# A change to a kernel

A Trainium2 kernel in raw Bass. Each change is traced through the code before it is run; then its result is given, and at the end why.

## The kernel

This version passes the check below. Parts that the changes do not touch are left out, as marked.

~~~python
import math
from contextlib import ExitStack
import concourse.bass as bass
from concourse import mybir
F32 = mybir.dt.float32
F32R = mybir.dt.float32r
BF16 = mybir.dt.bfloat16
I32 = mybir.dt.int32
U32 = mybir.dt.uint32
ALU = mybir.AluOpType
ACT = mybir.ActivationFunctionType
AX = mybir.AxisListType
P = 128
# ... lines 14 to 18 left out
        self.eng, self.sem, self.n = eng, sem, 0
# ... lines 20 to 26 left out
def wait(eng, sem, value):
    if not isinstance(value, int) or value > 0:
        eng.wait_ge(sem, value)
# ... lines 30 to 42 left out
def attend_latents(nc, g, io):
    NB, S, D, KC = g.NB, g.S, g.D, g.KC
    N = 2 * S
    NC = N // P
    DH = 64
    PAIRS, GROUPS = 8, 4
    INNER = PAIRS * P
    QSCALE = 1.0 / DH ** 0.5
    with ExitStack() as ctx:
        def sb(name, shape, dt=F32):
            return ctx.enter_context(nc.sbuf_tensor(name, shape, dt))
        def psum(name, shape):
            return ctx.enter_context(nc.psum_tensor(name, shape, F32))
        def sem(name):
            return ctx.enter_context(nc.semaphore(name))
        ctx_in, lat, xn = sb("a_ctx_in", [P, 2, D]), sb("a_lat", [P, 2, D]), sb("a_xn", [P, 4, D])
# ... lines 59 to 66 left out
        w_h, w_l = sb("a_w_h", [P, 3, KC, INNER], F32R), sb("a_w_l", [P, 3, KC, INNER], F32R)
# ... lines 68 to 86 left out
        normed, inputs_turned, filled = sem("a_normed"), sem("a_inputs_turned"), sem("a_filled")
# ... lines 88 to 94 left out
        y_done, added = sem("a_y_done"), sem("a_added")
# ... lines 96 to 105 left out
        with nc.Block() as block:
            @block.sync
            def _(sp):
# ... lines 109 to 113 left out
                def load_piece(i):
                    wait(sp, w_ready, i - 1)
                    if i < PIECES:
                        part = raw[i % 2][:, :].rearrange("p (w c n) -> p w c n", w=3, c=KC)
# ... lines 118 to 142 left out
            def _(pool):
# ... lines 144 to 150 left out
                def split_piece(i):
                    pool.wait_ge(w_in[i % 2], 16 * sum(3 if n < PIECES else 1 for n in range(i % 2, i + 1, 2)))
                    if i < PIECES:
                        full_w = raw[i % 2][:, :].rearrange("p (w n) -> p w n", w=3 * KC)
                        high, low = (w[:, :, :, :].rearrange("p w c n -> p (w c) n")[:, :, 2 * P * i:2 * P * (i + 1)]
                                     for w in (w_h, w_l))
                    else:
                        full_w = raw[i % 2][:, 0:PAIRS * D // 2].rearrange("p (r n) -> p r n", r=PAIRS // 2)
                        rows = slice((i - PIECES) * PAIRS // 2, (i - PIECES + 1) * PAIRS // 2)
                        high, low = out_h[:, rows, :], out_l[:, rows, :]
# ... lines 161 to 187 left out
            def _(pe):
                def threefold(out, pairs):
                    passes = [(s, m) for (sh, sl), (mh, ml) in pairs for s, m in ((sh, mh), (sh, ml), (sl, mh))]
# ... lines 191 to 233 left out
                def attend(b, r):
# ... lines 235 to 242 left out
                    for c in range(NC):
                        for h in range(2):
                            at = r % 2 * P + h * DH
# ... lines 246 to 253 left out
                def project_out(b):
                    pe.wait_ge(w_ready, PIECES + OUT_PIECES)
                    pe.wait_ge(ol_set, PAIRS * (b + 1))
                    for t in range(2):
                        at = slice(t * P, (t + 1) * P)
# ... lines 259 to 399 left out
            def _(dve):
# ... lines 401 to 457 left out
                def fill(b, kc):
                    dve.wait_ge(inputs_turned, KC * b + kc + 1)
                    wait(dve, kvl_set, KC * (b - 1) + kc + 1)
                    for which in range(2):
                        at = slice(which * S, (which + 1) * S)
# ... lines 463 to 498 left out
                def add(b):
                    dve.wait_ge(y_done, b + 1)
                    rows = g.x[:, bass.ds(2 * b, 2), :]
                    dve.tensor_tensor(rows, rows, q_p[:, :].rearrange("p (t d) -> p t d", t=2), ALU.add).then_inc(added, 1)
# ... lines 503 to 545 left out
class Norm:
    def __init__(self, ctx, nc, g, name):
        def sb(what, shape, dt):
            return [ctx.enter_context(nc.sbuf_tensor(f"{name}_{what}{i}", shape, dt)) for i in range(2)]
        def sem(what):
            return ctx.enter_context(nc.semaphore(f"{name}_{what}"))
        self.g = g
        NT = g.NT
        def of_tiles(what, shape):
            return ctx.enter_context(nc.sbuf_tensor(f"{name}_{what}", shape, F32))
        self.stats, self.mv = of_tiles("stats", [P, NT, 6]), of_tiles("mv", [P, NT, 2])
        self.std, self.rstd, self.tmp = of_tiles("std", [P, NT]), of_tiles("rstd", [P, NT]), of_tiles("tmp", [P, NT])
        self.xn = sb("xn", [P, 2, g.D], F32)
        self.full = sb("full", [P, g.KC, g.S], F32)
        self.have_var, self.have_std, self.normed = sem("have_var"), sem("have_std"), sem("normed")
        self.turned, self.filled = sem("turned"), sem("filled")
        self.high, self.low, self.chain = sem("high"), sem("low"), sem("chain")
# ... lines 563 to 575 left out
    def apply(self, dve, b, par):
        wait(dve, self.turned, b - 1)
# ... lines 578 to 581 left out
        ins.then_inc(self.normed, 1)
    def turn(self, pe, b, par):
        pe.wait_ge(self.normed, b + 1)
# ... lines 585 to 589 left out
        ins.then_inc(self.turned, 1)
    def fill(self, dve, b, par):
        dve.wait_ge(self.turned, b + 1)
        dve.tensor_copy(self.full[par][:, :, :], self.ps[par][:, :, :]).then_inc(self.filled, 1)
    def take_high(self, act, b, par):
        act.wait_ge(self.filled, b + 1)
        act.activation(self.g.xT_h[:, :, bass.ds(b * self.g.S, self.g.S)], self.full[par][:, :, :],
                       ACT.Copy).then_inc(self.high, 1)
    def take_low(self, pool, b, par):
        at = bass.ds(b * self.g.S, self.g.S)
        pool.wait_ge(self.high, b + 1)
        pool.tensor_tensor(self.g.xT_l[:, :, at], self.full[par][:, :, :], self.g.xT_h[:, :, at],
                           ALU.subtract).then_inc(self.low, 1)
def batches(eng, NB, step):
# ... lines 604 to 606 left out
    unrolled(eng, NB // 2, body)
def norm_and_route(nc, g, io):
    NB, KC, E = g.NB, g.KC, g.E
    with ExitStack() as ctx:
        def sem(name):
            return ctx.enter_context(nc.semaphore(name))
        router = ctx.enter_context(nc.sbuf_tensor("c_router", [P, KC, E], F32))
        logit_ps = [ctx.enter_context(nc.psum_tensor(f"c_logit{i}", [P, 2, E], F32)) for i in range(2)]
        r_in, logit_done, logit_set, kept = sem("c_r_in"), sem("c_logit_done"), sem("c_logit_set"), sem("c_kept")
        norm = Norm(ctx, nc, g, "c")
        with nc.Block() as block:
# ... lines 618 to 621 left out
            def _(pool):
                batches(pool, NB, lambda b, par, first, last: norm.take_low(pool, b, par))
            @block.scalar
            def _(act):
                def keep(b, par):
                    act.wait_ge(norm.normed, b + 1)
                    act.activation(g.xn[:, bass.ds(2 * b, 2), :], norm.xn[par][:, :, :], ACT.Copy).then_inc(kept, 1)
                def take_logits(b, par):
                    act.wait_ge(logit_done, b + 1)
# ... lines 631 to 640 stand in the diff
                take_logits(NB - 1, 1)
            @block.tensor
            def _(pe):
                def route(b, par):
                    pe.wait_ge(norm.filled, b + 1)
                    wait(pe, logit_set, b - 1)
                    for t in range(2):
                        for kc in range(KC):
                            ins = pe.matmul(logit_ps[par][:, t, :], norm.full[par][:, kc, t * P:(t + 1) * P],
                                            router[:, kc, :], start=(kc == 0), stop=(kc == KC - 1))
                    ins.then_inc(logit_done, 1)
                def step(b, par, first, last):
                    norm.turn(pe, b, par)
# ... lines 654 to 659 left out
            def _(dve):
                link = Chain(dve, norm.chain)
                def fill(b, par):
                    wait(dve, norm.low, b - 1)
                    wait(dve, logit_done, b - 1)
                    norm.fill(dve, b, par)
                def step(b, par, first, last):
                    wait(dve, kept, b - 1)
# ... lines 668 to 673 left out
def route_tokens(nc, g, io):
    NT, E, D, BLOCKS = g.NT, g.E, g.D, g.BLOCKS
    with ExitStack() as ctx:
        def sb(name, shape, dt=F32):
            return ctx.enter_context(nc.sbuf_tensor(name, shape, dt))
        def sem(name):
            return ctx.enter_context(nc.semaphore(name))
        top, score = sb("r_top", [P, NT]), sb("r_score", [P, NT])
        order, first = sb("r_order", [P, E]), sb("r_first", [P, NT])
# ... lines 683 to 774 left out
def run_experts(nc, g, io):
    D, KC, F, BLOCKS = g.D, g.KC, g.F, g.BLOCKS
    FC = F // P
    AHEAD = 4
    with ExitStack() as ctx:
        def sb(name, shape, dt=F32, n=2):
            return [ctx.enter_context(nc.sbuf_tensor(f"{name}{i}", shape, dt)) for i in range(n)]
        def psum(name, shape):
            return ctx.enter_context(nc.psum_tensor(name, shape, F32))
        def sem(name):
            return ctx.enter_context(nc.semaphore(name))
        rows, rowsT = sb("e_rows", [P, D], n=AHEAD), sb("e_rowsT", [P, KC, P])
        w_in, w_out = sb("e_w_in", [P, KC, 2 * F], n=AHEAD), sb("e_w_out", [P, FC, D], n=AHEAD)
        silu, hidden, hiddenT = sb("e_silu", [P, F]), sb("e_hidden", [P, F]), sb("e_hiddenT", [P, FC, P])
# ... lines 789 to 797 left out
        summed, result_set = sem("e_summed"), sem("e_result_set")
# ... lines 799 to 811 left out
        with nc.Block() as block:
# ... lines 813 to 832 left out
            def _(pe):
# ... lines 834 to 850 left out
                def down(j, q, i):
                    pe.wait_ge(hiddenT_set, j + 1)
                    pe.wait_ge(w_out_in[q], 16 * i + 16)
                    wait(pe, result_set, j)
                    for c in range(FC):
                        ins = pe.matmul(result_ps[:, :], hiddenT[q % 2][:, c, :], w_out[q][:, c, :],
                                        start=(c == 0), stop=(c == FC - 1))
                    ins.then_inc(summed, 1)
# ... lines 859 to 875 left out
            def _(act):
                def take_result(j, q, i):
                    act.wait_ge(summed, j + 1)
                    wait(act, stored[q % 2], 16 * ((AHEAD // 2) * i + q // 2))
                    act.activation(result[q % 2][:, :], result_ps[:, :], ACT.Copy).then_inc(result_set, 1)
# ... lines 881 to 889 left out
            def _(dve):
# ... lines 891 to 894 left out
                def set_hiddenT(j, q):
                    dve.wait_ge(hidden_turned, j + 1)
                    wait(dve, summed, j - 1)
                    dve.tensor_copy(hiddenT[q % 2][:, :, :], hiddenT_ps[:, :, :]).then_inc(hiddenT_set, 1)
                def step(j, q, i, first, last):
# ... lines 900 to 906 left out
                    dve.tensor_tensor(hidden[q % 2][:, :], up_ps[q % 2][:, :], silu[q % 2][:, :], ALU.mult).then_inc(hidden_set, 1)
# ... lines 908 to 910 left out
def shared_expert(nc, g, io):
    D, KC, F, NT = g.D, g.KC, g.F, g.NT
    FC = F // P
    N = 512
    TILES = N // P
    GROUPS = NT // TILES
    with ExitStack() as ctx:
        def sb(name, shape, dt=F32):
            return ctx.enter_context(nc.sbuf_tensor(name, shape, dt))
        def psum(name, shape):
            return ctx.enter_context(nc.psum_tensor(name, shape, F32))
        def sem(name):
            return ctx.enter_context(nc.semaphore(name))
        names = ("L0_ffn_w_gate_T", "L0_ffn_w_up_T", "L0_ffn_w_down_T")
        raw = [sb("s_raw_g", [P, KC, F]), sb("s_raw_u", [P, KC, F]), sb("s_raw_d", [P, FC, D])]
# ... lines 926 to 932 stand in the diff
        w_in, wh_set, wl_set = sem("s_w_in"), sem("s_wh_set"), sem("s_wl_set")
        gated, upped, silu_set, hidden_set = sem("s_gated"), sem("s_upped"), sem("s_silu_set"), sem("s_hidden_set")
        high, low, summed, added = sem("s_high"), sem("s_low"), sem("s_summed"), sem("s_added")
        gathered = sem("s_gathered")
        with nc.Block() as block:
            @block.sync
            def _(sp):
# ... lines 940 to 942 left out
            def _(act):
                act.wait_ge(w_in, 48)
                for i in range(3):
                    act.activation(w_h[i][:, :, :], raw[i][:, :, :], ACT.Copy).then_inc(wh_set, 1)
                def silu_of(s, n):
                    act.wait_ge(gated, n + 1)
                    wait(act, hidden_set, n - 1)
# ... lines 950 to 957 stand in the diff
                        high_of(s, FC * grp + s, grp)
            @block.gpsimd
            def _(pool):
                for t in range(g.NT):
                    pool.indirect_dma_start(g.xn[:, t, :], None, g.rows_out[:, :],
                                            bass.IndirectOffsetOnAxis(ap=g.row_of[:, t:t + 1], axis=0)
                                            ).then_inc(gathered, 16)
                pool.wait_ge(gathered, 16 * g.NT)
            @block.tensor
            def _(pe):
                def product(out, i, c, grp, done):
                    at = slice(grp * N, (grp + 1) * N)
                    passes = [(w, x, kc) for kc in range(KC)
                              for w, x in ((w_h, g.xT_h), (w_h, g.xT_l), (w_l, g.xT_h))]
                    for k, (w, x, kc) in enumerate(passes):
# ... lines 973 to 978 stand in the diff
                        n = FC * grp + c
# ... lines 980 to 1000 stand in the diff
                    for i in range(2):
                        rows = g.x[:, grp * TILES + 2 * i:grp * TILES + 2 * i + 2, :]
                        ins = dve.tensor_tensor(rows, rows, sum_ps[i][:, :, :], ALU.add)
                    ins.then_inc(added, 1)
                for i in range(3):
                    dve.wait_ge(wh_set, i + 1)
                    dve.tensor_tensor(w_l[i][:, :, :], raw[i][:, :, :], w_h[i][:, :, :], ALU.subtract).then_inc(wl_set, 1)
                for grp in range(GROUPS):
                    for c in range(FC):
                        n = FC * grp + c
                        dve.wait_ge(silu_set, n + 1)
                        dve.wait_ge(upped, n + 1)
                        wait(dve, low, n - 1)
# ... lines 1014 to 1020 stand in the diff
        def sem(name):
            return ctx.enter_context(nc.semaphore(name))
        raw = [ctx.enter_context(nc.sbuf_tensor(f"g_raw{i}", [P, g.KC, g.D], F32)) for i in range(3)]
        out_raw = ctx.enter_context(nc.sbuf_tensor("g_out_raw", [P, g.OUT_GROUPS, g.D], F32))
        loaded, zeroed, raw_set = sem("g_loaded"), sem("g_zeroed"), sem("g_raw_set")
        wh_set, wl_set = sem("g_wh_set"), sem("g_wl_set")
        splits = [(g.w_l[i], raw[i], g.w_h[i]) for i in range(3)] + [(g.out_l, out_raw, g.out_h)]
        LOADS = 3 + 4 + 4
        norm = Norm(ctx, nc, g, "g")
        with nc.Block() as block:
            @block.sync
            def _(sp):
                for i, name in enumerate(("Wq", "Wk", "Wv")):
# ... lines 1034 to 1043 left out
            def _(pool):
                pool.memset(out_raw[:, :, :], 0.0).then_inc(zeroed, 1)
                for n, (low, full, high) in enumerate(splits):
                    pool.wait_ge(wh_set, n + 1)
                    pool.tensor_tensor(low[:, :, :], full[:, :, :], high[:, :, :], ALU.subtract).then_inc(wl_set, 1)
                batches(pool, NB, lambda b, par, first, last: norm.take_low(pool, b, par))
            @block.scalar
            def _(act):
# ... lines 1052 to 1056 left out
                for _, full, high in splits:
                    act.activation(high[:, :, :], full[:, :, :], ACT.Copy).then_inc(wh_set, 1)
# ... lines 1059 to 1065 left out
            def _(dve):
                link = Chain(dve, norm.chain)
                def fill(b, par):
                    wait(dve, norm.low, b - 1)
# ... lines 1070 to 1076 left out
                dve.tensor_scalar(g.bias_q[:, :], g.bias_q[:, :], 1.0 / g.D ** 0.5, None, ALU.mult).then_inc(raw_set, 1)
# ... lines 1078 to 1081 left out
def attend_context(nc, g, io):
    NB, S, D, KC = g.NB, g.S, g.D, g.KC
    HEADS, DH = 16, 16
    PER = P // DH
    UNITS, GROUPS, PAD = 16, 4, 32
    with ExitStack() as ctx:
        def sb(name, shape, dt=F32):
            return ctx.enter_context(nc.sbuf_tensor(name, shape, dt))
        def psum(name, shape):
            return ctx.enter_context(nc.psum_tensor(name, shape, F32))
        def sem(name):
            return ctx.enter_context(nc.semaphore(name))
        w_h, w_l, out_h, out_l = g.w_h, g.w_l, g.out_h, g.out_l
# ... lines 1095 to 1120 left out
        scored, max_set, exp_set, turned = sem("h_scored"), sem("h_max_set"), sem("h_exp_set"), sem("h_turned")
# ... lines 1122 to 1124 left out
        y_done, added, biased = sem("h_y_done"), sem("h_added"), sem("h_biased")
        ctx_dram = io["ctx_T"].rearrange("(c p) t -> p c t", p=P)
        with nc.Block() as block:
# ... lines 1128 to 1259 left out
            def _(pe):
                def threefold(out, stationary, moving, kcs):
                    passes = [(s, m) for kc in kcs
# ... lines 1263 to 1275 left out
                def project_q(b):
                    at = bass.ds(b * S, S)
# ... lines 1278 to 1290 left out
                def score(b, par, u):
# ... lines 1292 to 1298 left out
                    at, heads = slice(half * P, (half + 1) * P), slice(2 * pair, 2 * pair + 2)
# ... lines 1300 to 1329 left out
                def project_out(b):
                    pe.wait_ge(ol_set, GROUPS * b + GROUPS)
                    wait(pe, added, b)
                    for t in range(2):
                        at = slice(t * P, (t + 1) * P)
# ... lines 1335 to 1365 left out
            def _(dve):
# ... lines 1367 to 1387 left out
                def invert(b, grp):
# ... lines 1389 to 1391 left out
                    dve.reciprocal(one_inverse[:, :, :], total[:, grp % 2, :, :]).then_inc(recip_set, 1)
                    dve.wait_ge(recip_set, n + 1)
                    dve.tensor_copy(inverse[grp % 2][:, :, :, :],
                                    one_inverse[:, :, :].unsqueeze(3).to_broadcast([P, 2, 4, PAD])).then_inc(inv_set, 1)
                def set_out(b, grp):
                    n = GROUPS * b + grp
                    dve.wait_ge(o_done, n + 1)
                    dve.tensor_copy(scale_T[:, grp % 2, :], out_p[:, 1, :]).then_inc(scaleT_set, 1)
                    dve.wait_ge(scaleT_set, n + 1)
                    wait(dve, ol_set, n - 1)
                    dve.tensor_tensor(o_full[grp % 2][:, :], out_p[:, 0, :], scale_T[:, grp % 2, :],
                                      ALU.mult).then_inc(o_set, 1)
                def add(b):
                    dve.wait_ge(y_done, b + 1)
                    dve.wait_ge(biased, b + 1)
                    rows = g.x[:, bass.ds(2 * b, 2), :]
                    dve.tensor_tensor(rows, rows, y_p[:, :, :], ALU.add).then_inc(added, 1)
# ... lines 1409 to 1440 left out
                add(NB - 1)
def norm_and_gate(nc, g, io):
    NB, S, KC, E = g.NB, g.S, g.KC, g.E2
    with ExitStack() as ctx:
        def sem(name):
            return ctx.enter_context(nc.semaphore(name))
        gate = ctx.enter_context(nc.sbuf_tensor("k_gate", [P, KC, E], F32))
        logit_ps = [ctx.enter_context(nc.psum_tensor(f"k_logit{i}", [P, 2, E], F32)) for i in range(2)]
        gate_in, logit_done, logit_set, kept = sem("k_gate_in"), sem("k_logit_done"), sem("k_logit_set"), sem("k_kept")
        norm = Norm(ctx, nc, g, "k")
        with nc.Block() as block:
            @block.sync
            def _(sp):
                sp.dma_start(gate[:, :, :], io["L1_ffn_gate_w_T"].rearrange("(c p) e -> p c e", p=P)).then_inc(gate_in, 16)
            @block.scalar
            def _(act):
                def take_logits(b, par):
                    act.wait_ge(logit_done, b + 1)
# ... lines 1459 to 1468 stand in the diff
            @block.tensor
            def _(pe):
                def route(b, par):
                    pe.wait_ge(norm.filled, b + 1)
                    wait(pe, logit_set, b - 1)
                    for t in range(2):
                        for kc in range(KC):
                            ins = pe.matmul(logit_ps[par][:, t, :], norm.full[par][:, kc, t * P:(t + 1) * P],
                                            gate[:, kc, :], start=(kc == 0), stop=(kc == KC - 1))
                    ins.then_inc(logit_done, 1)
                def step(b, par, first, last):
                    norm.turn(pe, b, par)
# ... lines 1481 to 1486 left out
            def _(dve):
                link = Chain(dve, norm.chain)
                def fill(b, par):
                    wait(dve, logit_done, b - 1)
                    norm.fill(dve, b, par)
                def step(b, par, first, last):
                    wait(dve, kept, b - 1)
                    norm.apply(dve, b, par)
# ... lines 1495 to 1516 left out
def choose_tokens(nc, g, io):
    NB, S, E, SLOTS = g.NB, g.S, g.E2, g.SLOTS
    ROWS = NB * E
    with ExitStack() as ctx:
        def sb(name, shape, dt=F32):
            return ctx.enter_context(nc.sbuf_tensor(name, shape, dt))
        def sem(name):
            return ctx.enter_context(nc.semaphore(name))
# ... lines 1525 to 1528 left out
        chosen, rank, none = sb("t_chosen", [ROWS, S]), sb("t_rank", [ROWS, S]), sb("t_none", [ROWS, S])
# ... lines 1530 to 1533 left out
        ready, turned = sem("t_ready"), sem("t_turned")
        ranked, returned, chain, none_set = sem("t_ranked"), sem("t_returned"), sem("t_chain"), sem("t_none_set")
        by_token = g.logits2[:, :, :, :].rearrange("p t b e -> p (t b) e")
        affinity = g.affinity[:, :, :].rearrange("p t (b e) -> p (t b) e", e=E)
        def along(ap):
            return ap.unsqueeze(2).to_broadcast([P, 2 * NB, E])
        with nc.Block() as block:
# ... lines 1541 to 1546 left out
            def _(pe):
                pe.wait_ge(ready, 1)
                for t in range(2):
                    ins = pe.transpose(rows_ps[:, t, :], g.affinity[:, t, :], g.ident[:, :])
                ins.then_inc(turned, 1)
# ... lines 1552 to 1556 left out
            def _(dve):
# ... lines 1558 to 1561 left out
                link(dve.tensor_reduce(total[:, :], by_token, AX.X, ALU.add))
                link(dve.reciprocal(inverse[:, :], total[:, :]))
                dve.tensor_tensor(affinity, by_token, along(inverse[:, :]), ALU.mult).then_inc(ready, 1)
                dve.wait_ge(turned, 1)
                link(dve.tensor_copy(work[0][:, :], rows_ps[:, :, :].rearrange("r t p -> r (t p)")))
                for i in range(SLOTS // 8):
                    link(dve.max(top[:, :], work[i % 2][:, :]))
                    link(dve.match_replace(work[1 - i % 2][:, :], top[:, :], work[i % 2][:, :], -1.0))
                link(dve.tensor_scalar(chosen[:, :], work[SLOTS // 8 % 2][:, :], 0.0, None, ALU.is_lt))
                dve.wait_ge(none_set, 2)
                link(dve.tensor_tensor_scan(rank[:, :], chosen[:, :], none[:, :], 0.0, ALU.add, ALU.add))
# ... lines 1573 to 1585 stand in the diff
        def sem(name):
            return ctx.enter_context(nc.semaphore(name))
        x_h = [ctx.enter_context(nc.sbuf_tensor(f"l_x_h{i}", [P, 2, D], F32R)) for i in range(2)]
# ... lines 1589 to 1595 stand in the diff
        with nc.Block() as block:
            @block.gpsimd
            def _(pool):
                def step(b, par, first, last):
# ... lines 1600 to 1605 stand in the diff
                def high_x(b, par):
                    wait(act, collected, b - 1)
                    act.activation(x_h[par][:, :, :], g.xn[:, bass.ds(2 * b, 2), :], ACT.Copy).then_inc(xh_set, 1)
                def step(b, par, first, last):
                    if last < 2:
                        high_x(b + 1, 1 - par)
                    act.wait_ge(collected, b + 1)
                    for kc in range(KC):
                        ins = act.activation(place_of(g.xin_h, kc, b), ps[par][kc][:, :, :], ACT.Copy)
                    ins.then_inc(high, 1)
                high_x(0, 0)
                batches(act, NB, step)
# ... lines 1618 to 1624 stand in the diff
                        passes = [(x, t) for t in range(2) for x in (x_h[par], x_l[par])]
                        for i, (x, t) in enumerate(passes):
                            ins = pe.matmul(ps[par][kc][:, :, :], x[:, t, kc * P:(kc + 1) * P], slots[par][:, t, :, :],
                                            start=(i == 0), stop=(i == len(passes) - 1))
                    ins.then_inc(collected, 1)
                batches(pe, NB, step)
            @block.vector
# ... lines 1632 to 1638 stand in the diff
                    dve.wait_ge(high, b + 1)
                    for kc in range(KC):
                        ins = dve.tensor_tensor(place_of(g.xin_l, kc, b), ps[par][kc][:, :, :],
                                                place_of(g.xin_h, kc, b), ALU.subtract)
                    ins.then_inc(low, 1)
                choose(0, 0)
                batches(dve, NB, step)
def run_choosing_experts(nc, g, io):
    NB, D, KC, E, SLOTS = g.NB, g.D, g.KC, g.E2, g.SLOTS
    CHUNKS = g.I // P
    N = NB * SLOTS
    TILES = N // P
    W = 2 * KC * P + D
    RAWS = 4
    with ExitStack() as ctx:
        def sb(name, shape, dt=F32):
            return ctx.enter_context(nc.sbuf_tensor(name, shape, dt))
        def sem(name):
            return ctx.enter_context(nc.semaphore(name))
        raw = [sb(f"n_raw{i}", [P, W]) for i in range(RAWS)]
        w_h, w_l = [sb(f"n_w_h{i}", [P, W], F32R) for i in range(RAWS)], [sb(f"n_w_l{i}", [P, W], F32R) for i in range(RAWS)]
        silu, hidden = [sb(f"n_silu{i}", [P, N]) for i in range(2)], [sb(f"n_hidden{i}", [P, N]) for i in range(2)]
        hid_h = [sb(f"n_hid_h{i}", [P, N], F32R) for i in range(2)]
        hid_l = [sb(f"n_hid_l{i}", [P, N], F32R) for i in range(2)]
        result = sb("n_result", [P, TILES, D])
        gate_ps = [ctx.enter_context(nc.psum_tensor(f"n_gate{i}", [P, N], F32)) for i in range(2)]
        up_ps = [ctx.enter_context(nc.psum_tensor(f"n_up{i}", [P, N], F32)) for i in range(2)]
        sum_ps = [ctx.enter_context(nc.psum_tensor(f"n_sum{i}", [P, D], F32)) for i in range(TILES)]
        raw_in = [sem(f"n_raw_in{i}") for i in range(RAWS)]
        wh_set, wl_set, gated, upped = sem("n_wh_set"), sem("n_wl_set"), sem("n_gated"), sem("n_upped")
        silu_set, hidden_set, high, low = sem("n_silu_set"), sem("n_hidden_set"), sem("n_high"), sem("n_low")
# ... lines 1670 to 1673 left out
        with nc.Block() as block:
            @block.sync
            def _(sp):
                def step(e, first, last):
                    for m in range(CHUNKS):
                        if not first or m >= RAWS:
                            sp.wait_ge(wl_set, CHUNKS * e + m - RAWS + 1)
# ... lines 1681 to 1684 left out
            def _(act):
                def high_w(e, m):
                    act.wait_ge(raw_in[m % RAWS], 16 * ((CHUNKS // RAWS) * e + m // RAWS + 1))
                    wait(act, downed, CHUNKS * e + m - RAWS + 1)
                    act.activation(w_h[m % RAWS][:, :], raw[m % RAWS][:, :], ACT.Copy).then_inc(wh_set, 1)
                def step(e, first, last):
                    for m in range(CHUNKS):
# ... lines 1692 to 1703 left out
                        act.activation(hid_h[m % 2][:, :], hidden[m % 2][:, :], ACT.Copy).then_inc(high, 1)
                high_w(0, 0)
                high_w(0, 1)
                unrolled(act, E, step)
            @block.gpsimd
            def _(pool):
                def step(e, first, last):
                    for m in range(CHUNKS):
                        c = CHUNKS * e + m
# ... lines 1713 to 1719 stand in the diff
                    for r in range(2):
                        pool.dma_start(store[r, :, bass.ds(e, 1), :, :].rearrange("s e q d -> s (e q) d"),
                                       result[r * SLOTS:(r + 1) * SLOTS, :, :]).then_inc(stored, 16)
                unrolled(pool, E, step)
                keep(E - 1)
                pool.wait_ge(stored, 32 * E)
            @block.tensor
            def _(pe):
                def product(out, e, m, at, done):
                    passes = [(w, x, kc) for kc in range(KC)
                              for w, x in ((w_h, g.xin_h), (w_h, g.xin_l), (w_l, g.xin_h))]
                    for i, (w, x, kc) in enumerate(passes):
                        ins = pe.matmul(out[:, :], w[m % RAWS][:, at + kc * P:at + (kc + 1) * P],
                                        x[:, kc, bass.ds(e, 1), :, :].rearrange("p e b s -> p (e b s)"),
                                        start=(i == 0), stop=(i == len(passes) - 1))
                    ins.then_inc(done, 1)
                def down(e, m):
                    pe.wait_ge(low, CHUNKS * e + m + 1)
                    if m == 0:
                        wait(pe, taken, e)
                    at = slice(2 * KC * P, W)
                    for t in range(TILES):
                        of = slice(t * P, (t + 1) * P)
                        passes = ((hid_h, w_h), (hid_h, w_l), (hid_l, w_h))
                        for i, (h, w) in enumerate(passes):
                            ins = pe.matmul(sum_ps[t][:, :], h[m % 2][:, of], w[m % RAWS][:, at],
                                            start=(m == 0 and i == 0), stop=(m == CHUNKS - 1 and i == len(passes) - 1))
                    ins.then_inc(downed, 1)
                def step(e, first, last):
                    for m in range(CHUNKS):
                        c = CHUNKS * e + m
                        pe.wait_ge(wl_set, c + 1)
# ... lines 1752 to 1760 left out
            def _(dve):
                def take(e):
                    dve.wait_ge(downed, CHUNKS * (e + 1))
                    wait(dve, stored, 32 * e)
                    for t in range(TILES):
                        ins = dve.tensor_copy(result[:, t, :], sum_ps[t][:, :])
                    ins.then_inc(taken, 1)
                def step(e, first, last):
                    for m in range(CHUNKS):
# ... lines 1770 to 1772 left out
                        if not first or m >= 2:
                            dve.wait_ge(low, c - 1)
                        dve.tensor_tensor(hidden[m % 2][:, :], up_ps[m % 2][:, :], silu[m % 2][:, :],
                                          ALU.mult).then_inc(hidden_set, 1)
                        dve.wait_ge(high, c + 1)
                        dve.tensor_tensor(hid_l[m % 2][:, :], hidden[m % 2][:, :], hid_h[m % 2][:, :],
                                          ALU.subtract).then_inc(low, 1)
# ... lines 1780 to 1782 left out
                take(E - 1)
def return_tokens(nc, g, io):
    NB, D, E, SLOTS = g.NB, g.D, g.E2, g.SLOTS
    PAIRS = E * SLOTS // P
    with ExitStack() as ctx:
        def sb(name, shape, dt=F32):
            return [ctx.enter_context(nc.sbuf_tensor(f"{name}{i}", shape, dt)) for i in range(2)]
# ... lines 1790 to 1801 stand in the diff
        def halves(eng, step):
            def body(i, first, last):
                step(2 * i, 0, first, 1 if last else 0, i)
                step(2 * i + 1, 1, False, 2 if last else 0, i)
            unrolled(eng, NB // 2, body)
        with nc.Block() as block:
            @block.sync
            def _(sp):
                def step(b, par, first, last):
                    wait(sp, yl_set, b - 1)
                    sp.dma_start(y[par][:, :, :], results[:, bass.ds(b, 1), :, :]).then_inc(y_in[par], 16)
                batches(sp, NB, step)
            @block.gpsimd
            def _(pool):
                def step(b, par, first, last):
                    pool.wait_ge(yh_set, b + 1)
                    pool.tensor_tensor(y_l[par][:, :, :], y[par][:, :, :], y_h[par][:, :, :], ALU.subtract).then_inc(yl_set, 1)
                    if not first:
                        store(b - 1)
                def store(b):
                    pool.wait_ge(added, b + 1)
                    pool.dma_start(out[:, bass.ds(b, 1), :, :], g.x[:, bass.ds(2 * b, 2), :]).then_inc(stored, 16)
# ... lines 1824 to 1827 left out
            def _(act):
                def high_y(b, par, i):
                    act.wait_ge(y_in[par], 16 * i + 16)
                    wait(act, summed, b - 1)
                    act.activation(y_h[par][:, :, :], y[par][:, :, :], ACT.Copy).then_inc(yh_set, 1)
                def high_gates(b, par):
                    act.wait_ge(turned, b + 1)
                    wait(act, summed, b - 1)
                    for t in range(2):
                        ins = act.activation(gate_h[par][:, t, :, :], turn_ps[par][t][:, :, :], ACT.Copy)
                    ins.then_inc(high, 1)
# ... lines 1839 to 1846 left out
            def _(pe):
                def turn(b, par):
                    pe.wait_ge(weighed, b + 1)
                    wait(pe, low, b - 1)
                    for t in range(2):
                        for c in range(PAIRS):
                            ins = pe.transpose(turn_ps[par][t][:, c, :], gates[par][:, t, 2 * c:2 * c + 2, :], g.ident[:, :])
                    ins.then_inc(turned, 1)
                def step(b, par, first, last):
                    pe.wait_ge(low, b + 1)
                    pe.wait_ge(yl_set, b + 1)
                    wait(pe, added, b - 1)
                    for t in range(2):
                        passes = [(s, m, c) for c in range(PAIRS)
                                  for s, m in ((gate_h, y_h), (gate_h, y_l), (gate_l, y_h))]
                        for i, (s, m, c) in enumerate(passes):
                            ins = pe.matmul(sum_ps[par][:, t, :], s[par][:, t, c, :], m[par][:, c, :],
                                            start=(i == 0), stop=(i == len(passes) - 1))
                    ins.then_inc(summed, 1)
                    if not last:
                        turn(b + 2, par)
                turn(0, 0)
                turn(1, 1)
                batches(pe, NB, step)
# ... lines 1871 to 1883 stand in the diff
                    for t in range(2):
                        ins = dve.tensor_tensor(gate_l[par][:, t, :, :], turn_ps[par][t][:, :, :],
                                                gate_h[par][:, t, :, :], ALU.subtract)
                    ins.then_inc(low, 1)
                def step(b, par, first, last):
                    if not last:
                        weigh(b + 2, par)
                    if last < 2:
                        take_low(b + 1, 1 - par)
                    dve.wait_ge(summed, b + 1)
                    rows = g.x[:, bass.ds(2 * b, 2), :]
                    dve.tensor_tensor(rows, rows, sum_ps[par][:, :, :], ALU.add).then_inc(added, 1)
# ... lines 1896 to 1901 left out
    runs = [[numbers[0], numbers[0]]]
# ... lines 1903 to 1912 left out
def program(nc, io):
# ... lines 1914 to 1916 left out
    g.E, _, two_f = io["L0_ffn_gate_up_proj"].shape
    g.F = two_f // 2
    g.BLOCKS = g.NT + g.E - 1
    g.E2, chunks = io["L1_ffn_w"].shape[:2]
    g.I, g.SLOTS = chunks * P, g.S // g.E2 * 2
# ... lines 1922 to 1924 left out
    with ExitStack() as whole:
        def keep(ctx, name, shape, dt=F32):
            return ctx.enter_context(nc.sbuf_tensor(name, shape, dt))
# ... lines 1928 to 1959 left out
        g.affinity, g.place = keep(whole, "affinity", [P, 2, g.NB * g.E2]), keep(whole, "place", [P, 2, g.NB * g.E2])
        g.slot = keep(whole, "slot", [P, g.SLOTS])
# ... lines 1962 to 1974 left out
def lay_out(inputs):
# ... lines 1976 to 1993 left out
    down = a["L1_ffn_w_down"].reshape(e, d, i // P, P).transpose(0, 2, 3, 1)
# ... lines 1995 to 2009 left out
~~~

## The check

Each version is built for the chip and then run in the instruction-level simulator with its race detector on. The run must end, and the outputs must be finite and agree with the reference within bounds. A version can fail by a data race, a semaphore race, a deadlock, NaN or inf, wrong values, a read of memory that it has not written, or a refusal by the build. The simulator fills memory that was never written with NaN and refuses most reads of bytes that still belong to an earlier tile.

## Change 1, to the kernel above

~~~diff
--- before.py
+++ after.py
@@ -631,10 +631,10 @@
                     act.activation(g.logits[:, bass.ds(2 * b, 2), :], logit_ps[par][:, :, :],
                                    ACT.Copy).then_inc(logit_set, 1)
                 def step(b, par, first, last):
+                    keep(b, par)
                     if not first:
                         norm.take_high(act, b - 1, 1 - par)
                         take_logits(b - 1, 1 - par)
-                    keep(b, par)
                 norm.root(act)
                 batches(act, NB, step)
                 norm.take_high(act, NB - 1, 1)
@@ -926,7 +926,8 @@
         w_h = [sb("s_h_g", [P, KC, F], F32R), sb("s_h_u", [P, KC, F], F32R), sb("s_h_d", [P, FC, D], F32R)]
         w_l = [sb("s_l_g", [P, KC, F], F32R), sb("s_l_u", [P, KC, F], F32R), sb("s_l_d", [P, FC, D], F32R)]
         silu, hidden = [sb(f"s_silu{i}", [P, N]) for i in range(2)], [sb(f"s_hidden{i}", [P, N]) for i in range(2)]
-        hid_h, hid_l = sb("s_hid_h", [P, FC, N], F32R), sb("s_hid_l", [P, FC, N], F32R)
+        hid_h = [sb(f"s_hid_h{i}", [P, FC, N], F32R) for i in range(2)]
+        hid_l = [sb(f"s_hid_l{i}", [P, FC, N], F32R) for i in range(2)]
         gate_ps = [psum(f"s_gate{i}", [P, N]) for i in range(2)]
         up_ps = [psum(f"s_up{i}", [P, N]) for i in range(2)]
         sum_ps = [psum(f"s_sum{i}", [P, 2, D]) for i in range(2)]
@@ -950,8 +951,8 @@
                     act.activation(silu[s % 2][:, :], gate_ps[s % 2][:, :], ACT.Silu).then_inc(silu_set, 1)
                 def high_of(s, n, grp):
                     act.wait_ge(hidden_set, n + 1)
-                    wait(act, summed, grp)
-                    act.activation(hid_h[:, s, :], hidden[s % 2][:, :], ACT.Copy).then_inc(high, 1)
+                    wait(act, summed, grp - 1)
+                    act.activation(hid_h[grp % 2][:, s, :], hidden[s % 2][:, :], ACT.Copy).then_inc(high, 1)
                 for grp in range(GROUPS):
                     for s in range(FC):
                         silu_of(s, FC * grp + s)
@@ -973,6 +974,18 @@
                         ins = pe.matmul(out[:, :], w[i][:, kc, c * P:(c + 1) * P], x[:, kc, at],
                                         start=(k == 0), stop=(k == len(passes) - 1))
                     ins.then_inc(done, 1)
+                def down(grp):
+                    pe.wait_ge(wl_set, 3)
+                    pe.wait_ge(low, FC * (grp + 1))
+                    wait(pe, added, grp)
+                    high, low_part = hid_h[grp % 2], hid_l[grp % 2]
+                    passes = [(h, w, c) for c in range(FC)
+                              for h, w in ((high, w_h), (high, w_l), (low_part, w_h))]
+                    for t in range(TILES):
+                        for k, (h, w, c) in enumerate(passes):
+                            ins = pe.matmul(sum_ps[t // 2][:, t % 2, :], h[:, c, t * P:(t + 1) * P], w[2][:, c, :],
+                                            start=(k == 0), stop=(k == len(passes) - 1))
+                    ins.then_inc(summed, 1)
                 pe.wait_ge(wl_set, 2)
                 for grp in range(GROUPS):
                     for c in range(FC):
@@ -980,21 +993,15 @@
                         wait(pe, hidden_set, n - 1)
                         product(gate_ps[n % 2], 0, c, grp, gated)
                         product(up_ps[n % 2], 1, c, grp, upped)
-                    pe.wait_ge(wl_set, 3)
-                    pe.wait_ge(low, FC * (grp + 1))
-                    wait(pe, added, grp)
-                    passes = [(h, w, c) for c in range(FC)
-                              for h, w in ((hid_h, w_h), (hid_h, w_l), (hid_l, w_h))]
-                    for t in range(TILES):
-                        for k, (h, w, c) in enumerate(passes):
-                            ins = pe.matmul(sum_ps[t // 2][:, t % 2, :], h[:, c, t * P:(t + 1) * P], w[2][:, c, :],
-                                            start=(k == 0), stop=(k == len(passes) - 1))
-                    ins.then_inc(summed, 1)
+                        if c == 0 and grp:
+                            down(grp - 1)
+                down(GROUPS - 1)
             @block.vector
             def _(dve):
                 def low_hidden(n):
                     dve.wait_ge(high, n + 1)
-                    dve.tensor_tensor(hid_l[:, n % FC, :], hidden[n % 2][:, :], hid_h[:, n % FC, :],
+                    part = n // FC % 2
+                    dve.tensor_tensor(hid_l[part][:, n % FC, :], hidden[n % 2][:, :], hid_h[part][:, n % FC, :],
                                       ALU.subtract).then_inc(low, 1)
                 def add(grp):
                     dve.wait_ge(summed, grp + 1)
@@ -1014,7 +1021,9 @@
                         dve.tensor_tensor(hidden[c % 2][:, :], up_ps[c % 2][:, :], silu[c % 2][:, :],
                                           ALU.mult).then_inc(hidden_set, 1)
                         low_hidden(n)
-                    add(grp)
+                        if c == 1 and grp:
+                            add(grp - 1)
+                add(GROUPS - 1)
 def add_rows(nc, g, io):
     NB = g.NB
     with ExitStack() as ctx:
@@ -1459,10 +1468,10 @@
                     act.activation(g.logits2[:, :, bass.ds(b, 1), :].rearrange("p t b e -> p t (b e)"),
                                    logit_ps[par][:, :, :], ACT.Copy).then_inc(logit_set, 1)
                 def step(b, par, first, last):
+                    act.wait_ge(norm.normed, b + 1)
+                    act.activation(g.xn[:, bass.ds(2 * b, 2), :], norm.xn[par][:, :, :], ACT.Copy).then_inc(kept, 1)
                     if not first:
                         take_logits(b - 1, 1 - par)
-                    act.wait_ge(norm.normed, b + 1)
-                    act.activation(g.xn[:, bass.ds(2 * b, 2), :], norm.xn[par][:, :, :], ACT.Copy).then_inc(kept, 1)
                 norm.root(act)
                 batches(act, NB, step)
                 take_logits(NB - 1, 1)
@@ -1573,13 +1582,11 @@
                 dve.tensor_tensor(rank[:, :], rank[:, :], chosen[:, :], ALU.mult).then_inc(ranked, 1)
                 dve.wait_ge(returned, 1)
                 dve.tensor_copy(g.place[:, :, :], place_ps[:, :, :])
-def chosen_slots(dve, g, out, b):
+def chosen_slots(eng, g, out, b, t):
     E, SLOTS = g.E2, g.SLOTS
-    for t in range(2):
-        ins = dve.tensor_tensor(out[:, t, :, :],
-                                g.place[:, t, bass.ds(b * E, E)].unsqueeze(2).to_broadcast([P, E, SLOTS]),
-                                g.slot[:, :].unsqueeze(1).to_broadcast([P, E, SLOTS]), ALU.is_equal)
-    return ins
+    return eng.tensor_tensor(out[:, t, :, :],
+                             g.place[:, t, bass.ds(b * E, E)].unsqueeze(2).to_broadcast([P, E, SLOTS]),
+                             g.slot[:, :].unsqueeze(1).to_broadcast([P, E, SLOTS]), ALU.is_equal)
 def collect_tokens(nc, g, io):
     NB, D, KC, E, SLOTS = g.NB, g.D, g.KC, g.E2, g.SLOTS
     with ExitStack() as ctx:
@@ -1589,7 +1596,8 @@
         x_l = [ctx.enter_context(nc.sbuf_tensor(f"l_x_l{i}", [P, 2, D], F32R)) for i in range(2)]
         slots = [ctx.enter_context(nc.sbuf_tensor(f"l_slots{i}", [P, 2, E, SLOTS], F32R)) for i in range(2)]
         ps = [[ctx.enter_context(nc.psum_tensor(f"l_ps{i}{kc}", [P, E, SLOTS], F32)) for kc in range(KC)] for i in range(2)]
-        xh_set, xl_set, slots_set, collected = sem("l_xh_set"), sem("l_xl_set"), sem("l_slots_set"), sem("l_collected")
+        xh_set, xl_set, collected = sem("l_xh_set"), sem("l_xl_set"), sem("l_collected")
+        first_set, second_set = sem("l_first_set"), sem("l_second_set")
         high, low = sem("l_high"), sem("l_low")
         def place_of(part, kc, b):
             return part[:, kc, :, bass.ds(b, 1), :].rearrange("p e b s -> p e (b s)")
@@ -1600,6 +1608,7 @@
                     pool.wait_ge(xh_set, b + 1)
                     pool.tensor_tensor(x_l[par][:, :, :], g.xn[:, bass.ds(2 * b, 2), :], x_h[par][:, :, :],
                                        ALU.subtract).then_inc(xl_set, 1)
+                    chosen_slots(pool, g, slots[par], b, 1).then_inc(second_set, 1)
                 batches(pool, NB, step)
             @block.scalar
             def _(act):
@@ -1618,7 +1627,8 @@
             @block.tensor
             def _(pe):
                 def step(b, par, first, last):
-                    pe.wait_ge(slots_set, b + 1)
+                    pe.wait_ge(first_set, b + 1)
+                    pe.wait_ge(second_set, b + 1)
                     pe.wait_ge(xl_set, b + 1)
                     wait(pe, low, b - 1)
                     for kc in range(KC):
@@ -1632,7 +1642,7 @@
             def _(dve):
                 def choose(b, par):
                     wait(dve, collected, b - 1)
-                    chosen_slots(dve, g, slots[par], b).then_inc(slots_set, 1)
+                    chosen_slots(dve, g, slots[par], b, 0).then_inc(first_set, 1)
                 def step(b, par, first, last):
                     if last < 2:
                         choose(b + 1, 1 - par)
@@ -1713,7 +1723,7 @@
                         pool.wait_ge(wh_set, c + 1)
                         pool.tensor_tensor(w_l[m % RAWS][:, :], raw[m % RAWS][:, :], w_h[m % RAWS][:, :],
                                            ALU.subtract).then_inc(wl_set, 1)
-                        if m == 1 and not first:
+                        if m == 4 and not first:
                             keep(e - 1)
                 def keep(e):
                     pool.wait_ge(taken, e + 1)
@@ -1790,12 +1800,12 @@
         def sem(name):
             return ctx.enter_context(nc.semaphore(name))
         y, y_h, y_l = sb("u_y", [P, PAIRS, D]), sb("u_y_h", [P, PAIRS, D], F32R), sb("u_y_l", [P, PAIRS, D], F32R)
-        slots, gates = sb("u_slots", [P, 2, E, SLOTS]), sb("u_gates", [P, 2, E, SLOTS])
+        gates = sb("u_gates", [P, 2, E, SLOTS])
         gate_h, gate_l = sb("u_gate_h", [P, 2, PAIRS, P], F32R), sb("u_gate_l", [P, 2, PAIRS, P], F32R)
         turn_ps = [[ctx.enter_context(nc.psum_tensor(f"u_turn{i}{t}", [P, PAIRS, P], F32)) for t in range(2)] for i in range(2)]
         sum_ps = [ctx.enter_context(nc.psum_tensor(f"u_sum{i}", [P, 2, D], F32)) for i in range(2)]
         y_in = [sem(f"u_y_in{i}") for i in range(2)]
-        yh_set, yl_set, chosen, weighed, turned = sem("u_yh_set"), sem("u_yl_set"), sem("u_chosen"), sem("u_weighed"), sem("u_turned")
+        yh_set, yl_set, weighed, turned = sem("u_yh_set"), sem("u_yl_set"), sem("u_weighed"), sem("u_turned")
         high, low, summed, added, stored = sem("u_high"), sem("u_low"), sem("u_summed"), sem("u_added"), sem("u_stored")
         results = g.chosen_out.rearrange("b (c p) d -> p b c d", p=P)
         out = io["out"].rearrange("b (t p) d -> p b t d", p=P)
@@ -1871,13 +1881,12 @@
             @block.vector
             def _(dve):
                 def weigh(b, par):
-                    chosen_slots(dve, g, slots[par], b).then_inc(chosen, 1)
-                    dve.wait_ge(chosen, b + 1)
                     wait(dve, turned, b - 1)
                     for t in range(2):
-                        ins = dve.tensor_tensor(gates[par][:, t, :, :], slots[par][:, t, :, :],
-                                                g.affinity[:, t, bass.ds(b * E, E)].unsqueeze(2).to_broadcast([P, E, SLOTS]),
-                                                ALU.mult)
+                        for e in range(E):
+                            at = bass.ds(b * E + e, 1)
+                            ins = dve.tensor_scalar(gates[par][:, t, e, :], g.slot[:, :], g.place[:, t, at],
+                                                    g.affinity[:, t, at], ALU.is_equal, ALU.mult)
                     ins.then_inc(weighed, 1)
                 def take_low(b, par):
                     dve.wait_ge(high, b + 1)
~~~

### Trace

1. Hunks in order.
 - norm_and_route, ACT: `keep(b, par)` moves ahead of `take_high(b-1)` and `take_logits(b-1)`.
 - shared_expert: `hid_h`, `hid_l` become two buffers each, indexed by `grp % 2`; `high_of` waits `summed` at `grp - 1`.
 - shared_expert, PE: `down(grp - 1)` runs after the c = 0 products of grp, the last one after the loop.
 - shared_expert, DVE: `low_hidden` picks `n // FC % 2`; `add(grp - 1)` runs at c == 1, the last after the loop.
 - norm_and_gate, ACT: the copy to `g.xn` moves ahead of `take_logits(b-1)`.
 - `chosen_slots` handles one t on a given engine. In collect_tokens DVE does t = 0 (`first_set`) and Pool t = 1 (`second_set`); PE waits both.
 - run_choosing_experts, Pool: `keep(e - 1)` moves from m == 1 to m == 4.
 - return_tokens: `u_slots` and `chosen` go; `weigh` uses `tensor_scalar` per t and e.

2. norm_and_route. Can `keep(b)` wait on something that the later ACT work must give? It waits `normed` ≥ b+1, so `apply(b)`, which needs `turned` ≥ b-1 and `kept` ≥ b-1.
 - b = 0: nothing is outstanding. b = 1: `kept` ≥ 0 and `turned` ≥ 0 pass at once.
 - b = 5: `kept` ≥ 4 means keep(0..3), all earlier on ACT; `turned` ≥ 4 means turn(3).
 - A fill(4) placed before apply(5) would need `low` ≥ 3 and `logit_done` ≥ 3. Low 3 comes from take_high(2), done in ACT step 3. Route(2) needs `logit_set` ≥ 1, also earlier.
 
 The exact order in the DVE step is left out, but these counts leave slack. `full[par]` is guarded by `low` and `logit_done`, not by ACT order. The tail still takes NB-1. The reorder closes.

3. norm_and_gate has the same shape without `low`. The copy waits `normed` ≥ b+1; apply(b) needs `kept` ≥ b-1; route(b-1) needs `logit_set` ≥ b-2, given by ACT step b-1. No cycle appears, and each batch writes its own rows of `g.xn`.

4. shared_expert buffers: when is `hid_h[grp % 2]` rewritten? ACT at grp = 2 waits `summed` ≥ 1, so down(0), last reader of buffer 0, has completed. At grp = 3 it waits for 2, down(1). `hid_l` is written after `high` ≥ n+1, and that increment follows the same wait, so the order carries over to DVE. Grp 0 and 1 use fresh buffers and wait on nothing. The reader `down(grp)` waits `low` ≥ FC*(grp+1), which implies every high and low part of that group.

5. shared_expert progress. Take FC = 4.
 - PE grp 0: four pairs of products. Grp 1, c = 0: n = 4, `hidden_set` ≥ 3, products, then down(0) waits `low` ≥ 4 and `added` ≥ 0. DVE finishes low 3 without any add in between.
 - DVE grp 1: n = 4 needs silu(4) and `upped` 5, both from products issued before down(0); low 5 comes from high(4), with `summed` ≥ 0. Then n = 5 needs `upped` 6, which PE issues after down(0), and add(0) waits `summed` ≥ 1, already issued.
 - PE grp 2: down(1) waits `added` ≥ 1; add(0) sits in DVE's grp 1. ACT at grp 2 waits `summed` ≥ 1, satisfied before.
 - Last: down(GROUPS-1) waits `added` ≥ GROUPS-1, add(GROUPS-2) in the last loop group; then add(GROUPS-1).
 
 Does c == 1 exist? ACT indexes `gate_ps[s % 2]` while PE uses `n % 2`; over more than one group these agree only for even FC, so FC ≥ 2 there. With one group both conditional calls are empty anyway.

6. shared_expert PSUM: `down` writes `sum_ps` while ACT and DVE read gate and up tensors. The PSUM tensors separately named hold different banks if each fills one: [P,512] F32 is 2 KiB. `sum_ps` is read only by add, which waits `summed`, and rewritten after `added`. Within one bank the t%2 groups run one after another, so a start clears only bits of a finished group, as the Trainium skill on PSUM allows. Local names `high` and `low_part` in `down` do not hide the semaphore `low`.

7. SBUF growth in shared_expert is FC*N*4*2 = 4096*FC bytes per partition, 16 KiB at FC = 4. The persistent tensors and dimensions are left out, so no total can be formed; this remains a modest risk.

8. collect_tokens. Does Pool write `slots[par][:, 1]` while PE still reads batch b-2? Pool has no wait on `collected` itself. It waits `xh_set` ≥ b+1, and `high_x(b)` first has `wait(act, collected, b - 1)`. At b = 2 `xh_set` ≥ 3 implies `collected` ≥ 1, so matmuls of batch 0 are done. At b = 5 it implies 4, batch 3, same parity. Closed through ACT. DVE writes t = 0 only, so the halves are disjoint, and PE waits both counters.

9. Operands on Pool: `g.place`, `g.slot` and `slots` are SBUF, so the PSUM ban is not touched. The F32R output already occurs for `x_l` on Pool. Comparing in Pool's tensor_tensor is new among printed lines; the Trainium skill does not list a prohibition, and says elementwise work runs there slowly. `g.place` is copied by DVE at the end of the preceding block without increment. The block end has to order that; PE likewise reads `g.xin_l` in the next phase with no wait on `l_low`, so cross-engine order across blocks already carries. Whether Pool accepts is_equal is a small residual.

10. Pool at m == 4: does it exist, and can it block? `CHUNKS // RAWS` with RAWS = 4 requires a multiple of 4 for the raw_in counts. With CHUNKS = 4, m == 4 never comes, keep(0) is skipped, and take(1) waits `stored` ≥ 32 for ever. With 8 it exists. The value comes from `io["L1_ffn_w"].shape`, not printed, so this stays open.
 
 For 8: at e = 1, m = 4, wh_set needs high_w(1,4), which waits `downed` ≥ 9, so down(1,0), which waits `taken` ≥ 1. Thus take(0) has already run when keep(0) is reached. take(1) waits `stored` ≥ 32, issued in e = 1. The store reads `result`, rewritten only after that. The final keep(E-1) and wait of 32*E hold.

11. return_tokens: `gates` = (slot == place) * affinity, the same product as before, F32. `at` gives [P,1] scalars, both F32, meeting the Trainium skill's rule on VectorE that two scalars share a dtype. Inputs start at partition 0. Removing `chosen` removes its wait along with the intermediate it protected. `wait(dve, turned, b - 1)` still guards `gates[par]`: at b = 2 turn(0) is done. The last increment follows 2*E writes on strict-FIFO DVE. A register-based scalar offset is new in the printed lines; comparable code in `apply` is left out.

12. Forecast: no certain fault is found. The riskiest new access is Pool's write to `slots[par][:, 1]`, closed by `wait(act, collected, b - 1)` before `xh_set`. Residual doubts are CHUNKS = 4 (a deadlock), SBUF space, and a build refusal of new operands. A pass is the likeliest result.

Verdict before the run: it passes the check (chance of passing: 82 in 100).

### Result

The version was refused by the build.

~~~text
AssertionError: tensor_tensor on nc.gpsimd: is_equal with in0 dt.float32, in1 dt.float32 and out dt.float32r has no Pool-engine datapath: with a floating-point out the Pool engine runs only pow, or add, subtract and mult on floating-point inputs (neuron-cc: NCC_IBIR766 "the Pool engine only supports pow/add/subtract/mult for float TensorTensor", or NCC_IXCG966 / NCC_IXCG083 when in0 is a 32- or 64-bit integer); use nc.vector.tensor_tensor
  line 31, in unrolled: body(0, True, steps == 1)
  line 605, in body: step(2 * i, 0, first, 1 if last else 0)
  line 1611, in step: chosen_slots(pool, g, slots[par], b, 1).then_inc(second_set, 1)
  line 1587, in chosen_slots: return eng.tensor_tensor(out[:, t, :, :],
~~~

## Trying a fix

Step 9 left Pool's acceptance of `is_equal` as a small residual, but the build refuses it. The message says that `tensor_tensor` on `nc.gpsimd` with `is_equal`, two float32 inputs and a float32r output has no Pool datapath: with a floating-point output Pool runs only `pow`, or add, subtract and mult on floating-point inputs. The call is the added line `chosen_slots(pool, g, slots[par], b, 1).then_inc(second_set, 1)`, reached at line 1611. The repair can issue that comparison on an engine which has it and still raise `second_set` for PE. `choose` on DVE already issues the t = 0 half, behind `wait(dve, collected, b - 1)`, which guards the whole of `slots[par]`. The other printed Pool `tensor_tensor` calls only subtract, and `weigh` compares on DVE.

~~~diff
--- before.py
+++ after.py
@@ -1609,5 +1609,4 @@
                     pool.tensor_tensor(x_l[par][:, :, :], g.xn[:, bass.ds(2 * b, 2), :], x_h[par][:, :, :],
                                        ALU.subtract).then_inc(xl_set, 1)
-                    chosen_slots(pool, g, slots[par], b, 1).then_inc(second_set, 1)
                 batches(pool, NB, step)
             @block.scalar
@@ -1644,4 +1643,5 @@
                     wait(dve, collected, b - 1)
                     chosen_slots(dve, g, slots[par], b, 0).then_inc(first_set, 1)
+                    chosen_slots(dve, g, slots[par], b, 1).then_inc(second_set, 1)
                 def step(b, par, first, last):
                     if last < 2:
~~~

Both comparisons now run on VectorE, as before the change. Each counter still rises once per batch, PE waits for both, and `collected` guards both writes, so no new wait or cycle arises. The refusal came before later phases were built and may hide a fault there: the `tensor_scalar` with register-offset scalars in `weigh`, or `m == 4` if CHUNKS is 4. The rest of the change traces cleanly, so a pass is likely. Chance of passing: 85 in 100.

The patched version passed the check.

The run confirms that the refused Pool call was the only fault this check met; the patched version was not run on a chip. The patch cures the fault for the check. It gives up Pool's share of the slot comparison, so both halves stay on VectorE and `second_set` now follows `first_set` on that engine. The rest of change 1 stays, though no hunk was tested alone.

## Why change 1 failed

The rule that decides the case is in the build's message: an engine must have a datapath for the ALU operation together with its input and output dtypes, and Pool's `tensor_tensor` has none for a comparison that writes a floating-point output. Before the change, `chosen_slots` was called only with `dve`, so the comparison stayed on VectorE. No schedule or semaphore value enters into the refusal.

On a chip. The build refuses this version, so no program exists and nothing reaches a chip.

The trace in hindsight. Step 9 reached the right instruction and let it go: "Whether Pool accepts is_equal is a small residual." It treated the lack of a known prohibition as near-permission, and took the legality of an `F32R` output from `x_l`, which shows only that subtract is accepted. Before the change the printed Pool compute instructions are `tensor_tensor` with `ALU.subtract` and a `memset`; none compares. That made `ALU.is_equal` the untried part, deserving far more weight than step 12 gave it.

Step 7's risk did not come about: the patched version met no refusal for SBUF space.

Step 3 is off by one: `logit_set` ≥ b-2 needs take_logits(b-3), which ACT runs in step b-2, not b-1. The count is met earlier than the step says, so its conclusion stands.

Step 10's doubt, that `m == 4` might never come, is answered by the run: the patched version keeps that line and ends without a deadlock. Step 11's register-offset scalars of `tensor_scalar` are kept as well and were accepted. Neither was a fault under this check.

To carry over. When a change puts a `tensor_tensor` on Pool, check the ALU operation together with the input and output dtypes against what Pool runs: by this message, with a floating-point output, only pow, or add, subtract and mult on floating-point inputs.
